# A change to a kernel

A Trainium2 kernel in raw Bass for eight cores. Each change is traced through the code before it is run; then its result is given, and at the end why.

## The inputs

From the reference program:

~~~python
kernel_name = 'mk_conv_seq_d2_conv_nchw512_594d44'
~~~

The reference program's inputs, by name, type and shape, before any split over the cores:

~~~text
x: float32 [8, 512, 32, 32]
L0_conv_w_qkv: float32 [1536, 512]
L0_conv_w_proj: float32 [512, 512]
L0_conv_gamma: float32 [512]
L0_conv_beta: float32 [512]
L1_conv_norm_w: float32 [512]
L1_conv_norm_b: float32 [512]
L1_conv_qkv_w: float32 [1536, 512]
L1_conv_qkv_b: float32 [1536]
L1_conv_proj_w: float32 [512, 512]
L1_conv_proj_b: float32 [512]
~~~

## The kernel

This version passes the check below. Parts that the changes do not touch are left out, as marked.

~~~python
import math
from contextlib import ExitStack
import concourse.bass as bass
import concourse.mybir as mybir
import numpy as np
F32 = mybir.dt.float32
F16 = mybir.dt.float16
ALU = mybir.AluOpType
ACT = mybir.ActivationFunctionType
AX = mybir.AxisListType
CORES = 8
LAYERS = 2
P = 128
HALF = 64
COLS = 512
GROUP = 64
EPS = 1e-5
WEIGHT_SCALE = 16.0
SHIFT_UNIT = 1024.0
HEADROOM = 256.0
SLOTS = 32
QK_FIRST = (3, 1, 1)
OPEN_MAX_SLOTS = (0, 4)
B_SLOTS = ((5, 12), (1, 12), (0, 12), (0, 10))
SHIFT_B = (12, 12, 12, 12)
A_SLOTS = ((15, 28), (13, 27), (13, 27))
SHIFT_A = (28, 28, 27)
# ... lines 28 to 44 stand in the diff
LAST_SUM_SLOTS = {29: (0,), 30: (1,), 31: (2, 3)}
OPEN_WEIGHT_ACTS = {6: 0, 8: 1, 11: 2, 13: 3}
# ... lines 47 to 62 left out
def build_program():
    C, N = 512, 1024
    CT = C // P
    PAIRS = CT
    MT = N // P
    NH = N // COLS
    QT = COLS // P
    PW = 3 * P
    ATT = PAIRS * SLOTS
    UNITS = ATT // MT
    RING = 4
    EXP_SCALE = float(HALF) ** -0.5 / WEIGHT_SCALE ** 2
    UNSCALE = 1.0 / WEIGHT_SCALE ** 2
# ... lines 76 to 85 left out
    for L in range(LAYERS):
        items += [("v", L, 0, 1)]
        for p in range(PAIRS):
# ... lines 89 to 92 left out
            if p:
                items += [("turn", L, p - 1, half) for half in range(NH)]
            if p < PAIRS - 1:
                items += [("v", L, p + 1, half) for half in range(2 if p < PAIRS - 2 else 1)]
        items += [("turn", L, PAIRS - 1, half) for half in range(NH)]
# ... lines 98 to 104 stand in the diff
    maxima = []
    for L in range(LAYERS):
        for part in range(2):
# ... lines 108 to 113 left out
    MAX_INDEX = {m: n for n, m in enumerate(maxima)}
# ... lines 115 to 128 left out
        first, to = B_SLOTS[p]
# ... lines 130 to 168 left out
    SIDE = [side_slots(p) for p in range(PAIRS)]
    def of_layer(L, it):
# ... lines 171 to 184 stand in the diff
    LOWS_AT = {(*at, *place): (name, k) for (at, name, _), places in zip(WEIGHT_SETS, LOW_SLOTS)
               for k, place in enumerate(places)}
    assert [LOWS_AT[at] for at in sorted(LOWS_AT)] == in_time[2 * CT:]
    with ExitStack() as ctx:
        def sb(name, shape, dt):
            return ctx.enter_context(nc.sbuf_tensor(name, shape, dt))
        def bank(name):
            return ctx.enter_context(nc.psum_tensor(name, [P, COLS], F32))
        def sem(name):
            return ctx.enter_context(nc.semaphore(name))
# ... lines 195 to 198 left out
        x_f32 = sb("x_f32", [P, CT, N], F32)
        x_hi = sb("x_hi", [P, CT, N], F16)
        x_lo = sb("x_lo", [P, CT, N], F16)
# ... lines 202 to 209 left out
        h_f32 = xy = p_f32
# ... lines 211 to 220 left out
        group_mean = sb("group_mean", [P, P], F32)
        params = sb("params", [P, 8 * CT], F32)
        no_bias = sb("no_bias", [P, 1], F32)
        qkv_bias, proj_bias = params[:, 0:3 * CT], params[:, 3 * CT:4 * CT]
        gain = (params[:, 4 * CT:5 * CT], params[:, 6 * CT:7 * CT])
        offset = (params[:, 5 * CT:6 * CT], params[:, 7 * CT:8 * CT])
# ... lines 227 to 253 stand in the diff
        next_loaded = [sem(f"next_loaded{n}") for n in range(2)]
        proj_loaded, params_loaded = sem("proj_loaded"), sem("params_loaded")
        const_step, const_ready, params_ready = sem("const_step"), sem("const_ready"), sem("params_ready")
        w_high, w_low, x_high, x_low = sem("w_high"), sem("w_low"), sem("x_high"), sem("x_low")
        x_low_pool = sem("x_low_pool")
        open_made, open_act, open_low, open_rest = sem("open_made"), sem("open_act"), sem("open_low"), sem("open_rest")
        g_made, g_high, g_free = sem("g_made"), sem("g_high"), sem("g_free")
        proj_made, act_read, dve_read = sem("proj_made"), sem("act_read"), sem("dve_read")
        q_copied = [sem(f"q_copied{h}") for h in range(2)]
        k_copied = [sem(f"k_copied{h}") for h in range(2)]
        max_made, max_read = sem("max_made"), sem("max_read")
        rows_joined = sem("rows_joined")
        shift_placed = [sem("shift_placed0"), sem("shift_placed1")]
        late_shift_placed = sem("late_shift_placed")
        s_made, p_made, p_rest, p_rest_last = sem("s_made"), sem("p_made"), sem("p_rest"), sem("p_rest_last")
# ... lines 269 to 277 stand in the diff
        out_ready, stored = sem("out_ready"), sem("stored")
# ... lines 279 to 285 left out
        def half_cols(nh):
            return slice(nh * COLS, (nh + 1) * COLS)
# ... lines 288 to 291 left out
        def proj_bank(L, ot, nh):
            first = INDEX[("turn", L, PAIRS - 1, 1)] % 2
            if nh:
                return (m_bank[0:2] + s_bank)[ot]
            return g_bank[first] if ot % 2 == 0 else g_bank[1 - first]
# ... lines 297 to 307 left out
        def bias(L, column, rows=slice(0, P)):
            return qkv_bias[rows, column:column + 1] if L else no_bias[rows, :]
        POOL_RESTS = ATT // 2 - 1
# ... lines 311 to 317 stand in the diff
            return w[:, k, pair_cols(name[2])], stage(*name[1:])[:, k, :]
        def open_part(it):
            return "qk".index(it[0]), it[1]
        @block.sync
        def _(sp):
# ... lines 323 to 326 left out
            def place_shift(L, p, h, part=None):
# ... lines 328 to 330 left out
                if part is not None:
                    t0, t1, slot = part * QT, (part + 1) * QT, 2 * part
                row = q_b[r:r + 1, p % 2, h, t0 * P:t1 * P].rearrange("o (a n) -> o a n", a=t1 - t0)
                done = late_shift_placed if part == 1 else shift_placed[h]
# ... lines 335 to 341 stand in the diff
            def load_x(k, nh):
                sp.dma_start(x_f32[:, k, half_cols(nh)], x[k * P:(k + 1) * P, half_cols(nh)]).then_inc(x_loaded[nh][k], 16)
            def load_proj(L, part):
                if part or L:
                    sp.wait_ge(w_low, W_DONE[(PROJ, L if part else L - 1), 1 if part else CT - 1])
# ... lines 347 to 394 left out
        def _(pool):
# ... lines 396 to 418 left out
            def low_parts(L):
                for j in range(POOL_RESTS):
                    u, mt = (2 * j) // MT, (2 * j) % MT
                    pool.wait_ge(p_made, L * ATT + 2 * j + 2)
                    pool.tensor_tensor(p_lo[:, u % 2, mt:mt + 2, :],
                                       p_f32[:, j % RING, :].rearrange("p (t n) -> p t n", t=2),
                                       p_hi[:, u % 2, mt:mt + 2, :], ALU.subtract).then_inc(p_rest, 1)
            def open_layer(L):
                for n, it in enumerate(open_rests):
# ... lines 428 to 435 stand in the diff
                                                 v[:, 0, 0:QT, :, 0:HALF], ALU.subtract)
                    else:
                        (which, nh), h = open_part(what), it[1]
                        upper, lower, rows = ((q_a, q_b, own(h)), (k_a, k_a, own(1 - h)))[which]
                        ins = pool.tensor_tensor(lower[rows, 0, h, half_cols(nh)], open_whole[what][own(h), :],
                                                 upper[own(h), 0, h, half_cols(nh)], ALU.subtract)
                    ins.then_inc(open_rest, 1)
                pool.wait_ge(open_rest, (L + 1) * RESTS)
            def root(n):
# ... lines 445 to 459 stand in the diff
        def _(pe):
            def qkv_terms(p, which, k, cols):
                wh, wl = w_hi[:, k, qkv_cols(p, which)], w_lo[:, k, qkv_cols(p, which)]
                return [(wh, x_hi[:, k, cols]), (wh, x_lo[:, k, cols]), (wl, x_hi[:, k, cols])]
            def v_terms(p, mt):
                rows, terms = slice(mt * P, (mt + 1) * P), []
                for k in range(CT):
                    wh, wl = w_hi[:, k, qkv_cols(p, 2)], w_lo[:, k, qkv_cols(p, 2)]
                    terms += [(x_hi[:, k, rows], wh), (x_hi[:, k, rows], wl), (x_lo[:, k, rows], wh)]
                return terms
# ... lines 470 to 496 left out
            def maximum(item):
                what, L, p, h, *rest = item
                n = MAX_INDEX[item]
                if MAX_WAIT[n] is not None:
                    pe.wait_ge(max_read, MAX_WAIT[n] + 1)
                m = m_bank[MAX_BANK[n]]
                if what == "shift":
                    pe.wait_ge(rows_joined, SHIFTS[item] + 1)
                    pe.transpose(m[:, 0:P], full_rows, ident).then_inc(max_made, 1)
                else:
                    nt, mh = rest
                    rows = slice(0, P) if p or h else own(h)
                    pe.matmul(m[:, :], q_a[rows, p % 2, h, nt * P:(nt + 1) * P], k_a[rows, p % 2, h, half_cols(mh)],
                              start=True, stop=True).then_inc(max_made, 1)
            def project(L, ot, nh, k0, k1):
                o, terms = proj_bank(L, ot, nh), proj_terms(ot, nh, 0, CT)
                for k in range(k0, k1):
                    last = pe.matmul(o[:, :], *terms[k], start=(k == 0), stop=(k == len(terms) - 1))
                if k1 == len(terms):
                    last.then_inc(proj_made, 1)
            def proj_read(L, ot, nh):
                if L:
                    pe.wait_ge(out_ready, PROJ_INDEX[ot, nh] + 1)
                else:
                    pe.wait_ge(act_read, ACT_READ["y", ot, nh])
            def turn(L, p, half):
# ... lines 523 to 529 stand in the diff
                    last = pe.transpose(g[:, j * P:(j + 1) * P], o_pair[:, half * QT + j, :], ident[:, :])
                last.then_inc(g_made, 1)
# ... lines 532 to 575 left out
            def last_sum(L, mt):
# ... lines 577 to 593 left out
                if mt == MT - 1:
                    ins.then_inc(o_made, 1)
            def open_products(L, it, k):
# ... lines 597 to 603 stand in the diff
            def open_layer(L):
                for k in range(CT):
                    pe.wait_ge(w_low, W_DONE[(QKV, L, 0), k])
                    pe.wait_ge(*x_split(L, k, 0))
                    if k == 0 and L:
                        pe.wait_ge(o_read, L * UNITS)
# ... lines 610 to 645 stand in the diff
                    a = size // 2 + (n - rest.start) * (size // 2) // len(rest)
# ... lines 647 to 688 left out
            def close(L):
# ... lines 690 to 692 left out
                pe.wait_ge(p_made, (L + 1) * ATT - 1)
                project(L, 2, 1, 0, part)
# ... lines 695 to 730 stand in the diff
        @block.scalar
        def _(act):
            def weights_high(name, k):
                target, source = weight_parts(name, k, w_hi)
                act.activation(target, source, ACT.Copy, scale=WEIGHT_SCALE).then_inc(w_high, 1)
            def later_weights(name, k):
# ... lines 737 to 740 left out
                else:
                    act.wait_ge(next_loaded[name[2] % 2], 16 * (name[2] // 2 + 1))
# ... lines 743 to 753 stand in the diff
                            source = source[:, :].rearrange("p (m h d) -> p m h d", m=QT, h=2)
                        else:
                            source = source[:, :]
                        ins = act.activation(target, source, ACT.Copy)
# ... lines 758 to 808 left out
            def copy_y(ot, nh):
                act.wait_ge(proj_made, PROJ_INDEX[ot, nh] + 1)
                act.wait_ge(x_squared, ot + 1)
# ... lines 812 to 822 stand in the diff
                    evict(("turn", L, PAIRS - 1, 1))
                    return
                for what, ot, *nh in ACT_READS:
                    if what == "turn":
                        evict(("turn", L, PAIRS - 1, 1))
                    elif what == "y":
# ... lines 829 to 839 stand in the diff
            for k in range(CT):
# ... lines 841 to 846 left out
            open_layer(0)
# ... lines 848 to 854 stand in the diff
            close(1)
        @block.vector
        def _(dve):
# ... lines 858 to 863 left out
            def qk_low(L, p, which, nh, h, source):
                upper, lower, rows = ((q_a, q_b, own(h)), (k_a, k_a, own(1 - h)))[which]
                c, cols = which * CT + p, half_cols(nh)
                return dve.scalar_tensor_tensor(out=lower[rows, p % 2, h, cols], in0=source[own(h), :],
                                                scalar=bias(L, c, own(h)), in1=upper[own(h), p % 2, h, cols],
                                                op0=ALU.add, op1=ALU.subtract)
# ... lines 870 to 905 left out
            def divide(L, u):
# ... lines 907 to 911 left out
                dve.reciprocal(recip[:, u % 2, :], o[:, :, HALF]).then_inc(o_recip, 1)
                dve.wait_ge(o_recip, U + 1)
                dve.tensor_tensor(o_pair[:, nh * QT:(nh + 1) * QT, own(h)], o[:, :, 0:HALF],
# ... lines 915 to 922 stand in the diff
                for n, (nt, mh) in enumerate(OPEN_MAXIMA[0]):
                    if n == QT:
                        low(L, *open_lows[2])
# ... lines 926 to 935 left out
            def attend(L):
                for p in range(PAIRS):
                    maxes_at, _, evictions = SIDE[p]
                    for t in range(SLOTS):
# ... lines 940 to 954 left out
                        if p == PAIRS - 1 and t == LATE_DIVIDE_SLOT:
                            divide(L, UNITS - 2)
                        for it in evictions[t]:
                            evict(of_layer(L, it))
# ... lines 959 to 964 stand in the diff
                u, j = T // MT, T // 2
                dve.wait_ge(p_made, L * ATT + T + 1)
                dve.tensor_tensor(p_lo[:, u % 2, T % MT, :], p_f32[:, j % RING, half_cols(T % 2)],
                                  p_hi[:, u % 2, T % MT, :], ALU.subtract).then_inc(p_rest_last, 1)
            def square_of_y(ot, nh):
# ... lines 970 to 988 stand in the diff
                dve.wait_ge(x1_biased, ot + 1)
                cols = half_cols(nh)
                dve.scalar_tensor_tensor(out=y[:, ot, cols], in0=proj_bank(1, ot, nh)[:, :], scalar=UNSCALE,
                                         in1=x_f32[:, ot, cols], op0=ALU.mult, op1=ALU.add).then_inc(out_ready, 1)
            def close(L):
# ... lines 994 to 997 left out
                if L:
                    for n, (ot, nh) in enumerate(PROJ_ORDER):
                        if n == 2:
# ... lines 1001 to 1011 stand in the diff
            def link(*steps):
# ... lines 1013 to 1071 stand in the diff
                dve.tensor_tensor(x_lo[:, k, cols], x_f32[:, k, cols], x_hi[:, k, cols], ALU.subtract).then_inc(x_low, 1)
            for k in range(CT):
# ... lines 1074 to 1078 left out
            dve.wait_ge(params_loaded, 16)
            dve.tensor_scalar(qkv_bias, qkv_bias, WEIGHT_SCALE, None, ALU.mult).then_inc(params_ready, 1)
# ... lines 1081 to 1100 stand in the diff
    return nc
def kernel(x, L0_conv_w_qkv, L0_conv_w_proj, L0_conv_gamma, L0_conv_beta, L1_conv_norm_w, L1_conv_norm_b,
# ... lines 1103 to 1119 left out
    cores = list(range(CORES))
# ... lines 1121 to 1123 left out
~~~

## The check

Each version is built for the chip and then run in the instruction-level simulator with its race detector on. The run must end, and the outputs must be finite and agree with the reference within bounds. A version can fail by a data race, a semaphore race, a deadlock, NaN or inf, wrong values, a read of memory that it has not written, or a refusal by the build. The simulator fills memory that was never written with NaN and refuses most reads of bytes that still belong to an earlier tile.

## Change 1, to the kernel above

~~~diff
--- before.py
+++ after.py
@@ -28,17 +28,21 @@
 TURN_SLOTS = (None, (14, 16), (13, 15), (10, 11))
 V_SLOTS = ((16, 25), (16, 30), (18, 30))
 LAST_V_SLOTS = (0, 5)
-HELD = ((0, 1), (1, 1), (0, 0))
+HELD = ((0, 1), (1, 1), (2, 0))
 HELD_SLOTS = (14, 28)
 LATE_SUM_SLOTS = {26: (0,), 27: (1,), 28: (2, 3)}
 LATE_DIVIDE_SLOT, LATE_TURN_SLOT = 29, 30
-PROJ_ORDER = ((0, 0), (1, 0), (3, 0), (2, 0), (0, 1), (1, 1), (2, 1), (3, 1))
-ACT_READS = (("y", 0, 0), ("square", 0, 0), ("y", 1, 0), ("square", 1, 0), ("turn", 1), ("y", 3, 0), ("square", 3, 0),
-             ("y", 2, 0), ("square", 2, 0), ("y", 0, 1), ("square", 0, 1), ("y", 2, 1), ("y", 1, 1), ("y", 3, 1),
+PROJ_ORDER = ((2, 0), (3, 0), (1, 0), (0, 0), (0, 1), (1, 1), (2, 1), (3, 1))
+ACT_READS = (("y", 2, 0), ("square", 2, 0), ("y", 3, 0), ("square", 3, 0), ("turn", 1), ("y", 1, 0), ("square", 1, 0),
+             ("y", 0, 0), ("square", 0, 0), ("y", 0, 1), ("square", 0, 1), ("y", 2, 1), ("y", 1, 1), ("y", 3, 1),
              ("square", 1, 1))
-DVE_READS = (("cross", 0, 0), ("cross", 1, 0), ("turn", 1), ("cross", 3, 0), ("cross", 2, 0), ("cross", 1, 1),
-             ("cross", 0, 1), ("cross", 3, 1), ("cross", 2, 1), ("square", 2, 1), ("square", 3, 1))
+DVE_READS = (("cross", 2, 0), ("cross", 3, 0), ("turn", 1), ("early",), ("cross", 1, 0), ("cross", 0, 0),
+             ("columns", 0), ("cross", 1, 1), ("cross", 0, 1), ("cross", 3, 1), ("cross", 2, 1), ("square", 2, 1),
+             ("square", 3, 1))
 CROSS_FIRST = ((1, 1), (3, 1))
+EARLY_SLOT = 28
+X1_ORDER = ((0, 0), (1, 0), (2, 0), (3, 0), (0, 1), (1, 1), (2, 1), (3, 1))
+FROM_PSUM = ((0, 0), (1, 0), (0, 1), (1, 1), (2, 1), (3, 1))
 X1_BIAS_PAIR = 1
 X1_BIAS_SLOTS = {11: 0, 13: 1, 15: 2, 17: 3}
 SUM_SLOTS = {2: 0, 3: 1, 5: 2, 7: 3}
@@ -98,7 +102,8 @@
     INDEX = {item: n for n, item in enumerate(items)}
     PROJ_INDEX = {it: n for n, it in enumerate(PROJ_ORDER)}
     ACT_READ = {it: n + 1 for n, it in enumerate(i for i in ACT_READS if i[0] != "turn")}
-    DVE_READ = {it: n + 1 for n, it in enumerate(i for i in DVE_READS if i[0] != "turn")}
+    DVE_READ = {it: n + 1 for n, it in enumerate(i for i in DVE_READS if i[0] in ("cross", "square"))}
+    X1 = {it: n + 1 for n, it in enumerate(X1_ORDER)}
     HIGHS = {item: n for n, item in enumerate(i for i in items if i[0] in ("qk", "v", "turn"))}
     OPEN_MAXIMA = ([(nt, mh) for mh in range(2) for nt in range(QT)],
                    [(nt, mh) for nt in range(QT, MT) for mh in range(2)])
@@ -171,14 +176,18 @@
         return (it[0], L, *it[1:])
     Q0, Q1, K0, K1 = ("q", 0), ("q", 1), ("k", 0), ("k", 1)
     OPEN_MADE = {it: n for n, it in enumerate([Q0, K0, K1, Q1, "v"])}
+    OPEN_MADE = [OPEN_MADE, {it: n for n, it in enumerate([Q0, K0, "v", K1, Q1])}]
     open_acts = [("high", Q0, 0), ("high", K0, 0), ("high", K0, 1), ("high", Q0, 1), ("whole", K0), ("high", K1, 0),
                  ("whole", Q0), ("high", K1, 1), ("whole", K1), ("high", Q1, 0), ("high", Q1, 1), ("whole", Q1),
                  ("high", "v"), ("whole", "v")]
-    OPEN_ACT = {it: n for n, it in enumerate(open_acts)}
+    next_acts = [i for i in open_acts if i[1] in (Q0, K0)] + [i for i in open_acts if i[1] == "v"] + \
+        [i for i in open_acts if i[1] in (K1, Q1)]
+    open_acts = [open_acts, next_acts]
+    OPEN_ACT = [{it: n for n, it in enumerate(acts)} for acts in open_acts]
     open_lows = [(Q0, 0), (K0, 0), (K1, 0)]
     open_rests = [(K0, 1), (Q0, 1), (K1, 1), (Q1, 0), (Q1, 1), "v"]
     OPEN_REST = {it: n for n, it in enumerate(open_rests)}
-    ACTS, LOWS, RESTS = len(open_acts), len(open_lows), len(open_rests)
+    ACTS, LOWS, RESTS = len(open_acts[0]), len(open_lows), len(open_rests)
     WEIGHTS = {(*at, t): (name, k) for at, name, slots in WEIGHT_SETS for k, t in enumerate(slots)}
     in_time = [((QKV, 0, p), k) for p in range(2) for k in range(CT)] + [WEIGHTS[at] for at in sorted(WEIGHTS)]
     W_DONE = {it: n + 1 for n, it in enumerate(in_time)}
@@ -227,27 +236,26 @@
         maxes = sb("maxes", [P, 2, 2, MT], F32)
         shift_rows = sb("shift_rows", [MT, 3, P], F16)
         recip = sb("recip", [P, 2, QT], F32)
-        sums0 = sb("sums0", [P, NH, 2, CT], F32)
-        sums1 = sb("sums1", [P, 2, CT], F32)
         x_sums = sb("x_sums", [P, 2, CT], F32)
-        xy_sums = sb("xy_sums", [P, NH, CT], F32)
-        xy_sum = sb("xy_sum", [P, CT], F32)
-        y_sum, plain, plain_sq, cross = (sb(name, [P, CT], F32) for name in ("y_sum", "plain", "plain_sq", "cross"))
-        mean = [sb(f"mean{n}", [P, 2, CT], F32) for n in range(2)]
-        square = [sb(f"square{n}", [P, CT], F32) for n in range(2)]
+        late = sb("late", [P, NH, 7, CT], F32)
+        early = sb("early", [P, 5, CT], F32)
+        early_mean = sb("early_mean", [P, 5, CT], F32)
+        late_mean = sb("late_mean", [P, 6, CT], F32)
+        by_gain = sb("by_gain", [P, 5, CT], F32)
+        small = [sb(f"small{n}", [P, CT], F32) for n in range(9)]
         var = [sb(f"var{n}", [P, CT], F32) for n in range(2)]
         rstd = [sb(f"rstd{n}", [P, CT], F32) for n in range(2)]
         norm_a = [sb(f"norm_a{n}", [P, CT], F32) for n in range(2)]
         norm_b = [sb(f"norm_b{n}", [P, CT], F32) for n in range(2)]
-        tmp = [sb(f"tmp{n}", [P, CT], F32) for n in range(2)]
-        delta = sb("delta", [P, CT], F32)
+        norm_a_unscaled = sb("norm_a_unscaled", [P, CT], F32)
         res_bias = sb("res_bias", [P, CT], F32)
         minus_half = sb("minus_half", [P, CT], F32)
         s_bank = [bank("s_bank0"), bank("s_bank1")]
         o_bank = [bank("o_bank0"), bank("o_bank1")]
         m_bank = [bank("m_bank0"), bank("m_bank1"), o_bank[1]]
         g_bank = [bank("g_bank0"), bank("g_bank1")]
-        open_bank = {Q0: o_bank[0], Q1: o_bank[1], K0: g_bank[0], K1: g_bank[1], "v": s_bank[1]}
+        open_bank = [{Q0: o_bank[0], Q1: o_bank[1], K0: g_bank[0], K1: g_bank[1], "v": s_bank[1]},
+                     {Q0: o_bank[0], Q1: s_bank[1], K0: g_bank[0], K1: g_bank[1], "v": o_bank[1]}]
         x_loaded = [[sem(f"x_loaded{nh}_{k}") for k in range(CT)] for nh in range(NH)]
         w_loaded = [sem(f"w_loaded{k}") for k in range(CT)]
         pair_loaded = [sem(f"pair_loaded{p}") for p in range(1, PAIRS)]
@@ -269,9 +277,10 @@
         o_made, o_recip, o_read = sem("o_made"), sem("o_recip"), sem("o_read")
         links = sem("links")
         x1_made, h_made, x1_biased = sem("x1_made"), sem("h_made"), sem("x1_biased")
+        h_made_act = sem("h_made_act")
         x_squared, x_summed = sem("x_squared"), sem("x_summed")
-        sums_ready = sem("sums_ready")
-        mean_made = [sem(f"mean_made{n}") for n in range(2)]
+        early_ready, early_made, late_ready, late_made = (sem(name) for name in ("early_ready", "early_made", "late_ready",
+                                                                                 "late_made"))
         var_ready = [sem(f"var_ready{n}") for n in range(2)]
         rstd_ready = [sem(f"rstd_ready{n}") for n in range(2)]
         norm_ready = sem("norm_ready")
@@ -311,7 +320,7 @@
         def x_split(L, k, nh):
             if L == 0:
                 return x_low, nh * CT + k + 1
-            return (x_low, NH * CT + 1 + k // 2) if k in (0, CT - 1) else (x_low_pool, k)
+            return (x_low_pool, k + 1) if nh else (x_low, NH * CT + k + 1)
         def weight_parts(name, k, w):
             if name[0] == PROJ:
                 return w[:, k, 3 * C:4 * C], proj_in[:, k % 2, :]
@@ -335,7 +344,7 @@
                 sp.dma_start(row, shift_rows[0:t1 - t0, slot, :]).then_inc(done, 16)
             def open_layer(L):
                 for what, h in ((K1, 0), (K1, 1), (Q1, 0), (Q1, 1)):
-                    sp.wait_ge(open_act, L * ACTS + OPEN_ACT[("high", what, h)] + 1)
+                    sp.wait_ge(open_act, L * ACTS + OPEN_ACT[L][("high", what, h)] + 1)
                     (copy_k if what == K1 else copy_q)(L, 0, h)
                 place_shift(L, 0, 0, 0)
                 place_shift(L, 0, 0, 1)
@@ -428,8 +437,8 @@
                     what = it if it == "v" else it[0]
                     if n:
                         pool.wait_ge(open_rest, L * RESTS + n)
-                    pool.wait_ge(open_act, L * ACTS + max(OPEN_ACT[("whole", what)],
-                                                          OPEN_ACT[("high", "v") if it == "v" else ("high", *it)]) + 1)
+                    pool.wait_ge(open_act, L * ACTS + max(OPEN_ACT[L][("whole", what)],
+                                                          OPEN_ACT[L][("high", "v") if it == "v" else ("high", *it)]) + 1)
                     if it == "v":
                         ins = pool.tensor_tensor(v[:, 0, 0:QT, :, VL:VL + HALF],
                                                  open_whole["v"].rearrange("p (m h d) -> p m h d", m=QT, h=2),
@@ -445,15 +454,18 @@
                 pool.wait_ge(var_ready[n], 1)
                 pool.tensor_tensor(rstd[n][:, :], var[n][:, :], minus_half[:, :], ALU.pow).then_inc(rstd_ready[n], 1)
             def x_rest(k):
-                pool.wait_ge(h_made, k + 1)
-                pool.wait_ge(x_high, NH * CT + k + 1)
-                pool.tensor_tensor(x_lo[:, k, :], h_f32[:, k, :], x_hi[:, k, :], ALU.subtract).then_inc(x_low_pool, 1)
+                cols = half_cols(1)
+                pool.wait_ge(h_made_act, k + 1)
+                pool.wait_ge(x_high, (NH + 1) * CT + k + 1)
+                pool.tensor_tensor(x_lo[:, k, cols], h_f32[:, k, cols], x_hi[:, k, cols], ALU.subtract)\
+                    .then_inc(x_low_pool, 1)
             open_layer(0)
             low_parts(0)
             for n in range(2):
                 root(n)
-            x_rest(1)
-            x_rest(2)
+            for k in range(CT):
+                x_rest(k)
+            pool.wait_ge(x_low_pool, CT)
             open_layer(1)
             low_parts(1)
         @block.tensor
@@ -523,7 +535,7 @@
                 item = ("turn", L, p, half)
                 claim(item)
                 if p == PAIRS - 1 and half == 1:
-                    proj_read(L, 0, 0)
+                    proj_read(L, 2, 0)
                 pe.wait_ge(o_read, L * UNITS + 4 * p + 3 + half)
                 g = bank_of(item)
                 for j in range(QT):
@@ -597,7 +609,7 @@
                 which, nh = open_part(it)
                 terms = qkv_terms(0, which, k, half_cols(nh))
                 for n, term in enumerate(terms):
-                    last = pe.matmul(open_bank[it][:, :], *term, start=(k == 0 and n == 0),
+                    last = pe.matmul(open_bank[L][it][:, :], *term, start=(k == 0 and n == 0),
                                      stop=(k == CT - 1 and n == len(terms) - 1))
                 if k == CT - 1:
                     last.then_inc(open_made, 1)
@@ -610,36 +622,43 @@
                         pe.wait_ge(*free(("turn", L - 1, PAIRS - 1, 1)))
                     for it in (Q0, K0):
                         open_products(L, it, k)
+                terms = [t for j in range(QT) for t in v_terms(0, j)]
+                run = len(terms) // QT
+                def first_values(j):
+                    for k in range(run):
+                        last = pe.matmul(open_bank[L]["v"][:, j * P:(j + 1) * P], *terms[j * run + k], start=(k == 0),
+                                         stop=(k == run - 1))
+                    if j == QT - 1:
+                        last.then_inc(open_made, 1)
+                if L:
+                    for j in range(QT):
+                        first_values(j)
                 for k in range(CT):
                     pe.wait_ge(*x_split(L, k, 1))
                     open_products(L, K1, k)
                     if k == 0:
-                        pe.wait_ge(open_act, L * ACTS + OPEN_ACT[("high", K0, 0)] + 1)
+                        pe.wait_ge(open_act, L * ACTS + OPEN_ACT[L][("high", K0, 0)] + 1)
+                    if k == 0 and L:
+                        pe.wait_ge(x1_made, len(X1_ORDER))
                     maximum(("max", L, 0, 0, *OPEN_MAXIMA[0][k]))
-                if L:
-                    pe.wait_ge(p_made, L * ATT)
-                terms = [t for j in range(QT) for t in v_terms(0, j)]
-                run, done = len(terms) // QT, 0
+                    if L and k < 2:
+                        open_products(L, Q1, k)
                 for n in range(CT + QT):
-                    if n < CT:
+                    if (0, 2)[L] <= n < CT:
                         open_products(L, Q1, n)
-                    if n == 1:
-                        pe.wait_ge(open_act, L * ACTS + OPEN_ACT[("high", K1, 0)] + 1)
-                    if 1 <= n <= QT:
-                        maximum(("max", L, 0, 0, *OPEN_MAXIMA[0][QT + n - 1]))
-                    if n >= CT:
-                        for k in range((n - CT) * run, (n - CT + 1) * run):
-                            c = k // run
-                            last = pe.matmul(open_bank["v"][:, c * P:(c + 1) * P], *terms[k], start=(k % run == 0),
-                                             stop=(k % run == run - 1))
-                last.then_inc(open_made, 1)
-                pe.wait_ge(open_act, L * ACTS + OPEN_ACT[("whole", K1)] + 1)
+                    if n == (1, 2)[L]:
+                        pe.wait_ge(open_act, L * ACTS + OPEN_ACT[L][("high", K1, 0)] + 1)
+                    if (1, 2)[L] <= n < (1, 2)[L] + QT:
+                        maximum(("max", L, 0, 0, *OPEN_MAXIMA[0][QT + n - (1, 2)[L]]))
+                    if n >= CT and not L:
+                        first_values(n - CT)
+                pe.wait_ge(open_act, L * ACTS + OPEN_ACT[L][("whole", K1)] + 1)
                 pe.wait_ge(open_low, (L + 1) * LOWS)
                 size = len(terms)
                 products(("v", L, 0, 1), 0, size // 2)
                 pe.wait_ge(const_ready, 1)
                 maximum(("shift", L, 0, 0, 0))
-                pe.wait_ge(open_act, L * ACTS + OPEN_ACT[("high", Q1, 0)] + 1)
+                pe.wait_ge(open_act, L * ACTS + OPEN_ACT[L][("high", Q1, 0)] + 1)
                 rest = range(2 * QT, 2 * MT - OPEN_MAX_SLOTS[1])
                 for n in rest:
                     maximum(("max", L, 0, 0, *OPEN_MAXIMA[1][n - 2 * QT]))
@@ -695,36 +714,34 @@
                 for mt in range(MT - 2, MT):
                     last_sum(L, mt)
                 pe.wait_ge(*free(("turn", L, PAIRS - 1, 0)))
-                project(L, 0, 0, part, whole)
-                project(L, 1, 0, 0, whole)
+                project(L, 2, 0, part, whole)
+                project(L, 3, 0, 0, whole)
                 turn(L, PAIRS - 1, 1)
+                if L == 0:
+                    early_means()
                 pe.wait_ge(p_made, (L + 1) * ATT)
                 project(L, 3, 1, 0, part)
-                proj_read(L, 1, 0)
-                project(L, 3, 0, 0, whole)
+                proj_read(L, 3, 0)
+                project(L, 1, 0, 0, whole)
                 pe.wait_ge(*free(("turn", L, PAIRS - 1, 1)))
-                project(L, 2, 0, 0, whole)
+                project(L, 0, 0, 0, whole)
                 for ot in range(CT):
                     project(L, ot, 1, part, whole)
-            def group_means(n):
-                if n == 0:
-                    pe.wait_ge(act_read, len(ACT_READ))
-                    pe.wait_ge(dve_read, len(DVE_READ))
-                else:
-                    pe.wait_ge(sums_ready, 1)
-                means = m_bank[n][:, 0:2 * CT].rearrange("p (s c) -> p s c", s=2)
-                if n == 0:
-                    for nh in range(NH):
-                        ins = pe.matmul(means, group_mean[:, :], sums0[:, nh, :, :], start=(nh == 0), stop=(nh == NH - 1))
-                else:
-                    ins = pe.matmul(means, group_mean[:, :], sums1[:, :, :], start=True, stop=True)
-                ins.then_inc(mean_made[n], 1)
+            def early_means():
+                pe.wait_ge(early_ready, 1)
+                pe.wait_ge(o_read, UNITS)
+                pe.matmul(o_bank[1][:, 0:5 * CT].rearrange("p (s c) -> p s c", c=CT), group_mean[:, :], early[:, :, :],
+                          start=True, stop=True).then_inc(early_made, 1)
+            def late_means():
+                pe.wait_ge(late_ready, 1)
+                means = o_bank[1][:, 5 * CT:11 * CT].rearrange("p (s c) -> p s c", c=CT)
+                for nh in range(NH):
+                    ins = pe.matmul(means, group_mean[:, :], late[:, nh, 1:7, :], start=(nh == 0), stop=(nh == NH - 1))
+                ins.then_inc(late_made, 1)
             open_layer(0)
             attend(0)
             close(0)
-            pe.wait_ge(max_read, MAX_INDEX[("max", 1, 0, 0, 0, 0)])
-            for n in range(2):
-                group_means(n)
+            late_means()
             open_layer(1)
             attend(1)
             close(1)
@@ -743,11 +760,11 @@
                     act.wait_ge(g_made, INDEX[("v", 0, name[2], 1)] + 1)
                 weights_high(name, k)
             def open_layer(L):
-                for n, (what, it, *h) in enumerate(open_acts):
+                for n, (what, it, *h) in enumerate(open_acts[L]):
                     if L == 0 and n in OPEN_WEIGHT_ACTS:
                         later_weights((QKV, 0, 1), OPEN_WEIGHT_ACTS[n])
-                    act.wait_ge(open_made, L * len(OPEN_MADE) + OPEN_MADE[it] + 1)
-                    source = open_bank[it]
+                    act.wait_ge(open_made, L * len(OPEN_MADE[L]) + OPEN_MADE[L][it] + 1)
+                    source = open_bank[L][it]
                     if it == "v":
                         target = open_whole["v"] if what == "whole" else v[:, 0, 0:QT, :, 0:HALF]
                         if what == "high":
@@ -812,11 +829,11 @@
                 if (ot, nh) in CROSS_FIRST:
                     act.wait_ge(dve_read, DVE_READ["cross", ot, nh])
                 act.activation(y[:, ot, half_cols(nh)], proj_bank(0, ot, nh)[:, :], ACT.Identity, scale=UNSCALE,
-                               bias=no_bias[:, :], accum_out=sums0[:, nh, 0, ot:ot + 1]).then_inc(act_read, 1)
+                               bias=no_bias[:, :], accum_out=late[:, nh, 1, ot:ot + 1]).then_inc(act_read, 1)
             def square_y(ot, nh):
                 act.wait_ge(act_read, ACT_READ["y", ot, nh])
                 act.activation(x_lo[:, ot, half_cols(nh)], y[:, ot, half_cols(nh)], ACT.Square,
-                               accum_out=sums0[:, nh, 1, ot:ot + 1]).then_inc(act_read, 1)
+                               accum_out=late[:, nh, 2, ot:ot + 1]).then_inc(act_read, 1)
             def close(L):
                 evict(("turn", L, PAIRS - 1, 0))
                 if L:
@@ -829,11 +846,15 @@
                         copy_y(ot, *nh)
                     else:
                         square_y(ot, *nh)
-            def x_round(k):
+            def x_round(k, nh):
                 act.wait_ge(norm_ready, 1)
-                act.wait_ge(x1_made, k + 1)
-                act.activation(x_hi[:, k, :], x_f32[:, k, :], ACT.Identity, scale=norm_a[1][:, k:k + 1],
-                               bias=norm_b[1][:, k:k + 1]).then_inc(x_high, 1)
+                act.wait_ge(x1_made, X1[k, nh])
+                act.activation(x_hi[:, k, half_cols(nh)], x_f32[:, k, half_cols(nh)], ACT.Identity,
+                               scale=norm_a[1][:, k:k + 1], bias=norm_b[1][:, k:k + 1]).then_inc(x_high, 1)
+            def normalise(k):
+                cols = half_cols(1)
+                act.activation(h_f32[:, k, cols], x_f32[:, k, cols], ACT.Identity, scale=norm_a[1][:, k:k + 1],
+                               bias=norm_b[1][:, k:k + 1]).then_inc(h_made_act, 1)
             def split_x(k, nh):
                 act.wait_ge(x_loaded[nh][k], 16)
                 act.activation(x_hi[:, k, half_cols(nh)], x_f32[:, k, half_cols(nh)], ACT.Copy).then_inc(x_high, 1)
@@ -848,7 +869,10 @@
             attend(0)
             close(0)
             for k in range(CT):
-                x_round(k)
+                x_round(k, 0)
+            for k in range(CT):
+                x_round(k, 1)
+                normalise(k)
             act.wait_ge(params_ready, 1)
             open_layer(1)
             attend(1)
@@ -915,8 +939,8 @@
                                   recip[:, u % 2, :].unsqueeze(2).to_broadcast([P, QT, HALF]), ALU.mult)\
                     .then_inc(o_read, 1)
             def low(L, it, h):
-                dve.wait_ge(open_act, L * ACTS + OPEN_ACT[("high", it, h)] + 1)
-                qk_low(L, 0, *open_part(it), h, open_bank[it]).then_inc(open_low, 1)
+                dve.wait_ge(open_act, L * ACTS + OPEN_ACT[L][("high", it, h)] + 1)
+                qk_low(L, 0, *open_part(it), h, open_bank[L][it]).then_inc(open_low, 1)
             def open_layer(L):
                 for it, h in open_lows[0:2]:
                     low(L, it, h)
@@ -959,6 +983,8 @@
                         if L == 0 and p == X_SUM_PAIR and t in X_SUM_SLOTS:
                             k = X_SUM_SLOTS[t]
                             dve.tensor_reduce(x_sums[:, 0, k:k + 1], x_f32[:, k, :], AX.X, ALU.add).then_inc(x_summed, 1)
+                        if L == 0 and p == PAIRS - 1 and t == EARLY_SLOT:
+                            early_terms()
                         if (L, p, t, 2) in LOWS_AT:
                             weights_low(*LOWS_AT[L, p, t, 2])
             def last_rest(L, T):
@@ -970,19 +996,19 @@
                 dve.wait_ge(act_read, ACT_READ["y", ot, nh])
                 cols = half_cols(nh)
                 dve.scalar_tensor_tensor(out=x_lo[:, ot, cols], in0=y[:, ot, cols], scalar=1.0, in1=y[:, ot, cols], op0=ALU.mult, op1=ALU.mult,
-                                         accum_out=sums0[:, nh, 1, ot:ot + 1])
+                                         accum_out=late[:, nh, 2, ot:ot + 1])
                 dve.engine_nop().then_inc(dve_read, 1)
             def x_times_y(ot, nh):
                 cols = half_cols(nh)
                 if (ot, nh) in CROSS_FIRST:
                     dve.wait_ge(proj_made, PROJ_INDEX[ot, nh] + 1)
-                    source, scale = proj_bank(0, ot, nh)[:, :], UNSCALE
+                    source = proj_bank(0, ot, nh)[:, :]
                 else:
                     dve.wait_ge(act_read, ACT_READ["y", ot, nh])
-                    source, scale = y[:, ot, cols], 1.0
-                dve.scalar_tensor_tensor(out=x_hi[:, ot, cols], in0=source, scalar=scale,
-                                         in1=x_f32[:, ot, cols], op0=ALU.mult, op1=ALU.mult,
-                                         accum_out=xy_sums[:, nh, ot:ot + 1])
+                    source = y[:, ot, cols]
+                dve.scalar_tensor_tensor(out=x_hi[:, ot, cols], in0=x_f32[:, ot, cols], scalar=offset[0][:, ot:ot + 1],
+                                         in1=source, op0=ALU.add, op1=ALU.mult,
+                                         accum_out=late[:, nh, 0, ot:ot + 1])
                 dve.engine_nop().then_inc(dve_read, 1)
             def finish(ot, nh):
                 dve.wait_ge(proj_made, CT * NH + PROJ_INDEX[ot, nh] + 1)
@@ -1001,11 +1027,16 @@
                             evict(("turn", L, PAIRS - 1, 1))
                         finish(ot, nh)
                     return
-                for what, ot, *nh in DVE_READS:
+                for what, *at in DVE_READS:
+                    ot, nh = at[0] if at else 0, at[1:]
                     if what == "turn":
                         evict(("turn", L, PAIRS - 1, 1))
                     elif what == "cross":
                         x_times_y(ot, *nh)
+                    elif what == "early":
+                        early_variance()
+                    elif what == "columns":
+                        late_columns(ot)
                     else:
                         square_of_y(ot, *nh)
             chain = [0]
@@ -1013,59 +1044,122 @@
                 for ins in steps:
                     ins.then_inc(links, 1)
                 chain[0] += len(steps)
-                dve.wait_ge(links, chain[0])
-            def variance(n):
-                dve.wait_ge(mean_made[n], 1)
-                means = m_bank[n][:, 0:2 * CT].rearrange("p (s c) -> p s c", s=2)
-                link(dve.tensor_copy(mean[n][:, :, :], means))
-                link(dve.tensor_tensor(square[n][:, :], mean[n][:, 0, :], mean[n][:, 0, :], ALU.mult))
-                dve.scalar_tensor_tensor(out=var[n][:, :], in0=mean[n][:, 1, :], scalar=EPS, in1=square[n][:, :],
-                                         op0=ALU.add, op1=ALU.subtract).then_inc(var_ready[n], 1)
-            def factors0():
-                a, off, t = norm_a[0][:, :], norm_b[0][:, :], tmp[0][:, :]
-                ys, sv, sq, cr = y_sum[:, :], plain[:, :], plain_sq[:, :], cross[:, :]
-                total = sums1[:, 0, :]
+                return chain[0]
+            def need(n):
+                dve.wait_ge(links, n)
+            def small_one(n):
+                return small[n][:, :]
+            def early_terms():
+                gamma, beta, one_x = by_gain[:, 1, :], offset[0][:, :], x_sums[:, 0, :]
+                plain, counts = early[:, 0, :], early[:, 1, :]
+                both, scaled = small_one(0), small_one(1)
                 dve.wait_ge(x_squared, CT)
                 dve.wait_ge(x_summed, CT)
-                dve.wait_ge(act_read, len(ACT_READ))
-                dve.wait_ge(dve_read, len(DVE_READ))
-                link(dve.tensor_tensor(ys, sums0[:, 0, 0, :], sums0[:, 1, 0, :], ALU.add),
-                     dve.tensor_tensor(sq, sums0[:, 0, 1, :], sums0[:, 1, 1, :], ALU.add),
-                     dve.tensor_tensor(xy_sum[:, :], xy_sums[:, 0, :], xy_sums[:, 1, :], ALU.add))
+                link(dve.tensor_copy(gamma, gain[0][:, :]), dve.tensor_copy(by_gain[:, 2, :], gain[0][:, :]))
+                link(dve.scalar_tensor_tensor(out=plain, in0=beta, scalar=float(N), in1=one_x, op0=ALU.mult, op1=ALU.add))
+                need(link(dve.tensor_scalar(counts, gain[0][:, :], float(N), None, ALU.mult)))
+                for ot in range(CT):
+                    factor = UNSCALE if (ot, 1) in CROSS_FIRST else 1.0
+                    link(dve.tensor_scalar(by_gain[:, 0, ot:ot + 1], gain[0][:, ot:ot + 1], factor, None, ALU.mult))
+                link(dve.tensor_tensor(by_gain[:, 3, :], gamma, gamma, ALU.mult),
+                     dve.tensor_tensor(by_gain[:, 4, :], gamma, gamma, ALU.mult),
+                     dve.tensor_tensor(early[:, 3, :], gamma, plain, ALU.mult),
+                     dve.tensor_tensor(early[:, 4, :], gamma, counts, ALU.mult))
+                need(link(dve.tensor_tensor(both, one_x, plain, ALU.add)))
+                need(link(dve.tensor_tensor(scaled, both, beta, ALU.mult)))
+                dve.tensor_tensor(early[:, 2, :], x_sums[:, 1, :], scaled, ALU.add).then_inc(early_ready, 1)
+            def early_variance():
+                em = early_mean
+                dve.wait_ge(early_made, 1)
+                need(link(dve.tensor_copy(em[:, :, :], o_bank[1][:, 0:5 * CT].rearrange("p (s c) -> p s c", c=CT))))
+                need(link(dve.tensor_tensor(small_one(0), em[:, 0, :], em[:, 0, :], ALU.mult)))
+                link(dve.scalar_tensor_tensor(out=small_one(8), in0=em[:, 2, :], scalar=EPS, in1=small_one(0),
+                                              op0=ALU.add, op1=ALU.subtract))
+            def late_columns(nh):
+                first = 0 if nh else 1
+                if nh == 0:
+                    dve.wait_ge(act_read, max(ACT_READ[what, ot, 0] for what in ("y", "square") for ot in range(CT)))
+                    dve.wait_ge(dve_read, max(DVE_READ["cross", ot, 0] for ot in range(CT)))
+                else:
+                    dve.wait_ge(act_read, len(ACT_READ))
+                    dve.wait_ge(dve_read, len(DVE_READ))
+                link(dve.tensor_tensor(late[:, nh, 3:5, :], late[:, nh, 0:2, :], by_gain[:, first:first + 2, :], ALU.mult))
+                ins = dve.tensor_tensor(late[:, nh, 5:7, :], late[:, nh, 1:3, :], by_gain[:, 3:5, :], ALU.mult)
+                if nh:
+                    ins.then_inc(late_ready, 1)
+                else:
+                    link(ins)
+            def residual(ot, nh):
+                cols, a = half_cols(nh), norm_a[0]
+                source = y[:, ot, cols]
+                if (ot, nh) in FROM_PSUM:
+                    source, a = proj_bank(0, ot, nh)[:, :], norm_a_unscaled
+                dve.scalar_tensor_tensor(out=x_f32[:, ot, cols], in0=source, scalar=a[:, ot:ot + 1],
+                                         in1=x_f32[:, ot, cols], op0=ALU.mult, op1=ALU.add).then_inc(x1_made, 1)
+            def factors():
+                means = o_bank[1][:, 5 * CT:11 * CT].rearrange("p (s c) -> p s c", c=CT)
+                m1, s1, m_cross, m_gain, m_gain2, m_square = (late_mean[:, n, :] for n in range(6))
+                x_mean, counts, _, x_gain, counts2 = (early_mean[:, n, :] for n in range(5))
+                sq, t1, t3, t4, u, w1, z, inverse, c0 = (small_one(n) for n in range(9))
+                a, b = norm_a[0][:, :], norm_b[0][:, :]
+                dve.wait_ge(late_made, 1)
+                need(link(dve.tensor_copy(late_mean[:, :, :], means)))
+                first = link(dve.tensor_tensor(sq, m1, m1, ALU.mult))
+                second = link(dve.tensor_tensor(t1, m1, counts, ALU.mult), dve.tensor_tensor(t3, m1, x_gain, ALU.mult),
+                              dve.tensor_tensor(t4, m1, counts2, ALU.mult))
+                need(first)
+                dve.scalar_tensor_tensor(out=var[0][:, :], in0=s1, scalar=EPS, in1=sq, op0=ALU.add, op1=ALU.subtract)\
+                    .then_inc(var_ready[0], 1)
+                need(second)
+                third = link(dve.tensor_tensor(u, m_gain, t1, ALU.subtract), dve.tensor_tensor(w1, m_cross, t3, ALU.subtract),
+                             dve.scalar_tensor_tensor(out=z, in0=m_gain2, scalar=-2.0, in1=t4, op0=ALU.mult, op1=ALU.add))
+                dve.wait_ge(var_ready[0], 1)
+                link(dve.reciprocal(inverse, var[0][:, :]))
+                need(third)
+                fourth = link(dve.tensor_tensor(t4, z, m1, ALU.mult), dve.tensor_tensor(t1, u, u, ALU.mult),
+                              dve.tensor_tensor(t3, x_mean, u, ALU.mult))
+                need(fourth)
+                fifth = link(dve.tensor_tensor(t4, m_square, t4, ALU.add), dve.tensor_tensor(w1, w1, t3, ALU.subtract))
+                need(fifth)
+                need(link(dve.tensor_tensor(t4, t4, t1, ALU.subtract)))
+                need(link(dve.tensor_tensor(t4, inverse, t4, ALU.mult)))
+                sixth = link(dve.tensor_tensor(t4, t4, c0, ALU.add))
                 dve.wait_ge(rstd_ready[0], 1)
-                link(dve.tensor_tensor(a, rstd[0][:, :], gain[0][:, :], ALU.mult))
-                link(dve.tensor_tensor(t, mean[0][:, 0, :], a, ALU.mult),
-                     dve.tensor_tensor(sv, ys, a, ALU.mult),
-                     dve.tensor_tensor(sq, sq, a, ALU.mult))
-                link(dve.tensor_tensor(off, offset[0][:, :], t, ALU.subtract),
-                     dve.tensor_tensor(sv, sv, x_sums[:, 0, :], ALU.add),
-                     dve.scalar_tensor_tensor(out=sq, in0=xy_sum[:, :], scalar=2.0, in1=sq, op0=ALU.mult, op1=ALU.add))
-                link(dve.scalar_tensor_tensor(out=total, in0=off, scalar=float(N), in1=sv, op0=ALU.mult, op1=ALU.add),
-                     dve.tensor_tensor(sq, sq, a, ALU.mult),
-                     dve.tensor_tensor(res_bias[:, :], off, proj_bias[:, :], ALU.add))
-                link(dve.tensor_tensor(cr, total, sv, ALU.add),
-                     dve.tensor_tensor(sq, sq, x_sums[:, 1, :], ALU.add))
-                link(dve.tensor_tensor(cr, cr, off, ALU.mult))
-                dve.tensor_tensor(sums1[:, 1, :], sq, cr, ALU.add).then_inc(sums_ready, 1)
-            def residual(ot):
-                dve.scalar_tensor_tensor(out=x_f32[:, ot, :], in0=y[:, ot, :], scalar=norm_a[0][:, ot:ot + 1],
-                                         in1=x_f32[:, ot, :], op0=ALU.mult, op1=ALU.add).then_inc(x1_made, 1)
-            def factors1():
-                a = norm_a[1][:, :]
-                ins = dve.tensor_tensor(delta[:, :], mean[1][:, 0, :], norm_b[0][:, :], ALU.subtract)
+                need(sixth)
+                seventh = link(dve.tensor_tensor(t1, rstd[0][:, :], w1, ALU.mult))
+                eighth = link(dve.tensor_tensor(a, rstd[0][:, :], gain[0][:, :], ALU.mult),
+                              dve.tensor_tensor(u, rstd[0][:, :], u, ALU.mult),
+                              dve.scalar_tensor_tensor(out=norm_a_unscaled[:, :], in0=rstd[0][:, :], scalar=UNSCALE,
+                                                       in1=gain[0][:, :], op0=ALU.mult, op1=ALU.mult))
+                need(seventh)
+                dve.scalar_tensor_tensor(out=var[1][:, :], in0=t1, scalar=2.0, in1=t4, op0=ALU.mult, op1=ALU.add)\
+                    .then_inc(var_ready[1], 1)
+                need(eighth)
+                ninth = link(dve.tensor_tensor(sq, m1, a, ALU.mult), dve.tensor_tensor(u, u, x_mean, ALU.add))
+                residual(*X1_ORDER[0])
+                need(ninth)
+                tenth = link(dve.tensor_tensor(b, offset[0][:, :], sq, ALU.subtract))
+                need(tenth)
+                eleventh = link(dve.tensor_tensor(u, b, u, ALU.subtract))
+                link(dve.tensor_tensor(res_bias[:, :], b, proj_bias[:, :], ALU.add))
+                need(eleventh)
+                need(link(dve.tensor_tensor(u, u, gain[1][:, :], ALU.mult)))
                 dve.wait_ge(rstd_ready[1], 1)
-                link(ins, dve.tensor_tensor(a, rstd[1][:, :], gain[1][:, :], ALU.mult))
-                link(dve.tensor_tensor(tmp[1][:, :], delta[:, :], a, ALU.mult))
-                link(dve.tensor_tensor(norm_b[1][:, :], offset[1][:, :], tmp[1][:, :], ALU.subtract))
-                dve.engine_nop().then_inc(norm_ready, 1)
+                twelfth = link(dve.tensor_tensor(z, rstd[1][:, :], u, ALU.mult))
+                link(dve.tensor_tensor(norm_a[1][:, :], rstd[1][:, :], gain[1][:, :], ALU.mult))
+                need(twelfth)
+                dve.tensor_tensor(norm_b[1][:, :], z, offset[1][:, :], ALU.add).then_inc(norm_ready, 1)
+                dve.wait_ge(norm_ready, 1)
             def normalise(ot):
-                dve.wait_ge(x1_made, ot + 1)
-                dve.tensor_scalar(h_f32[:, ot, :], x_f32[:, ot, :], norm_a[1][:, ot:ot + 1], norm_b[1][:, ot:ot + 1],
+                cols = half_cols(0)
+                dve.wait_ge(x1_made, X1[ot, 0])
+                dve.tensor_scalar(h_f32[:, ot, cols], x_f32[:, ot, cols], norm_a[1][:, ot:ot + 1], norm_b[1][:, ot:ot + 1],
                                   ALU.mult, ALU.add).then_inc(h_made, 1)
             def x_rest(k):
+                cols = half_cols(0)
                 dve.wait_ge(h_made, k + 1)
                 dve.wait_ge(x_high, NH * CT + k + 1)
-                dve.tensor_tensor(x_lo[:, k, :], h_f32[:, k, :], x_hi[:, k, :], ALU.subtract).then_inc(x_low, 1)
+                dve.tensor_tensor(x_lo[:, k, cols], h_f32[:, k, cols], x_hi[:, k, cols], ALU.subtract).then_inc(x_low, 1)
             def x_rest_half(k, nh):
                 cols = half_cols(nh)
                 dve.wait_ge(x_high, nh * CT + k + 1)
@@ -1081,20 +1175,22 @@
             open_layer(0)
             attend(0)
             close(0)
-            variance(0)
-            factors0()
-            residual(0)
-            variance(1)
-            residual(1)
-            factors1()
+            late_columns(1)
+            factors()
             normalise(0)
+            residual(*X1_ORDER[1])
+            x_rest(0)
             normalise(1)
-            x_rest(0)
-            residual(2)
-            residual(3)
+            residual(*X1_ORDER[2])
+            x_rest(1)
             normalise(2)
+            residual(*X1_ORDER[3])
+            x_rest(2)
             normalise(3)
-            x_rest(CT - 1)
+            residual(*X1_ORDER[4])
+            x_rest(3)
+            for at in X1_ORDER[5:]:
+                residual(*at)
             open_layer(1)
             attend(1)
             close(1)
~~~

### Trace

1. The diff in order.
   - Constants: third `HELD` entry becomes (2,0); `PROJ_ORDER`, `ACT_READS`, `DVE_READS` reordered; `EARLY_SLOT`, `X1_ORDER`, `FROM_PSUM` added.
   - Tables: `DVE_READ` filtered, `X1` added; `OPEN_MADE`, `OPEN_ACT`, `open_acts` become per-layer lists.
   - Buffers: `late`, `early`, `early_mean`, `late_mean`, `by_gain`, `small`, `norm_a_unscaled` replace the sums; `open_bank` is per layer (layer 1: Q1 in `s_bank[1]`, v in `o_bank[1]`).
   - Semaphores: `h_made_act`, `early_ready`, `early_made`, `late_ready`, `late_made` replace `sums_ready` and `mean_made`.
   - `x_split`, SP and Pool waits, Pool `x_rest`: the x split goes by column halves.
   - PE: `open_layer` computes v early in layer 1; `close` reordered; `early_means` and `late_means` added.
   - ACT: accumulators move to `late`; `x_round` by half; `normalise` for half 1.
   - DVE: new statistics algebra, residual by half from PSUM, new tail order.

2. Space. Removed per partition: 64+32+32+16+64+64+32+32+16 = 352 bytes. Added: 224+80+80+96+80+144+16 = 720. Growth is 368 bytes, plus two semaphores net; the totals lie in lines left out.

3. Does the new projection order deadlock or overwrite a bank? `proj_bank` puts (2,0) and (0,0) in `g_bank[first]`, (3,0) and (1,0) in the other. PE projects (2,0), (3,0); `turn` half 1 reuses `g_bank[first]` after `proj_read(L, 2, 0)`. In layer 0 that is ACT's `y` (2,0), its first read. `project(L, 1, 0…)` follows `proj_read(L, 3, 0)`, and (0,0) follows the turn's `free`. Completion order is (2,0),(3,0),(1,0),(0,0), then the nh=1 row, matching `PROJ_ORDER`. In layer 1 `out_ready` 1 and 2 are (2,0) and (3,0), finished before DVE's turn eviction at n == 2. No cycle.

4. Early statistics: does every wait precede what it needs? `early_terms` runs in pair 3, slot 28, and waits `x_squared` and `x_summed`; it ends with `early_ready`. PE waits `early_ready` and `o_read` of UNITS = 128/8 = 16, which the preceding turn also requires (12+3+1). It writes `o_bank[1]` columns 0:20. DVE's "early" entry comes after its turn, and PE's `early_means` after PE's turn, so neither waits on the other in a circle. The producers of `x_squared` are left out.

5. Late columns. Among layer-0 ACT reads without the turn, all nh=0 entries are numbers 1 to 8; the last is `square` (0,0). DVE waits that and its four crosses before `late_columns(0)`. Then cross (1,1) and (3,1) read PSUM, and ACT's `CROSS_FIRST` waits make its reads of those banks follow. `late_columns(1)` waits for all reads. PE then multiplies `late[:, nh, 1:7, :]`: rows 1, 2 from accumulators, 3:5 and 5:7 from DVE. Every row is written, before `late_ready`. `start` in `late_means` clears bits, not data, and early columns were copied out before.

6. Is the algebra the same value? Cross sums (x+β)·y; with `by_gain` row 0 carrying `UNSCALE` only for (1,1) and (3,1). For nh=0 rows 1:3 are γ, γ; for nh=1 rows 0:2 are factor·γ, γ. Early rows give E[x+β], E[γ], E[(x+β)²], E[γ(x+β)], E[γ²]. Then u = E[γ(y−m)], w1 = E[γ(x+β)(y−m)], z·m + `m_square` = E[γ²(y−m)²]. Variance = c0 + 2r(w1 − E[x+β]u) + r²(… − u²), with `inverse` standing for r². Mean is E[x+β]+ru, and `norm_b[1]` = r1·γ1·(b − mean)+β1. Since `residual` adds only a·y, this agrees.

7. Are the link counts safe? `need(first)` can wait while later links are in flight. All come from DVE, whose queue the Trainium skill (PSUM page) calls strict FIFO, so the count is reached by the intended increments. t4, t1 and t3 are overwritten only after `need(third)`; `c0` was linked in `early_variance`, under a smaller count than later needs. `norm_a[1]` is issued before the increment of `norm_ready`, on which DVE and ACT wait.

8. Residual from PSUM. (0,0), (1,0) stay in g banks, (0..3,1) in m0, m1, s0, s1. Each instruction has one PSUM tensor input, legal on DVE. Scale: PSUM sources take `norm_a_unscaled` (with `UNSCALE`), y sources `norm_a[0]`; `need(eighth)` covers both.

9. Who overwrites those banks? Layer-1 K0 in `g_bank[0]` starts after `x_low` 9, from `x_rest(0)`, issued after residuals (0,0) and (1,0). For (1,0) the order rests on DVE's FIFO queue. K1 needs `x_low_pool` 1, hence `x_high` 13, hence `x1_made` 5. The first maximum and Q1 in `s_bank[1]` follow `x1_made` 8. v in `o_bank[1]` follows all four K0/Q0 rounds, long after DVE copied the means.

10. Split by halves. x_high is 8 after layer 0, 9..12 for half 0, 13..16 for half 1; DVE waits `NH * CT + k + 1`, Pool `(NH + 1) * CT + k + 1`. `normalise` on ACT raises `h_made_act` after each `x_round(k, 1)`. ACT writes `h_f32`, alias of `p_f32`, only after `norm_ready`, which depends on Pool's `rstd_ready`, issued after `low_parts(0)`. x_lo scratch squares end before `late_ready`.

11. Opening order in layer 1. PE makes Q0, K0, v, K1, Q1, as `OPEN_MADE[1]` says; ACT reads Q0/K0, v, K1, Q1. v rows below 512 need only half 0. PE's wait for high K1,0 is at n == 2, after K1 is complete; four maxima follow. DVE's `low` for K1 comes after four maxima, which need only K0. No circle. Could ACT's earlier `open_whole` writes hit `h_f32` while Pool still reads half 1? The allocation of `open_whole` is left out, so no fault is shown. The choice of `MAX_BANK`, which could put a maximum on v's `o_bank[1]`, is also left out.

12. Does Q1 leave `s_bank[1]` before scores? Q1's last ACT read is number 14 of 14, as v's was; Pool's Q1 rests wait for it. The exact score wait is left out.

13. Weighing: no printed line shows a fault. The riskiest new access is the PSUM residual of (1,0) in a bank that K1 retakes, closed by `pe.wait_ge(*x_split(L, k, 0))` on an `x_low` increment issued after that residual. What remains is a possible race in unseen aliasing. The forecast is a pass.

Verdict before the run: it passes the check (chance of passing: 77 in 100).

### Result

The version passed the check.

## Why change 1 passed

A near version failed with a data race:

~~~text
RaceCondition: Serialization hazard (Pool instruction with Q7 core 4 reading SBUF partitions 64-79 then Pool instruction with Q7 core 0 reading SBUF partitions 64-79): the earlier instruction is Pool instruction #103 and engine Pool is only synchronized with Pool instructions through #99 when the current instruction issues; two Q7 cores both reading, or both writing, the same 16 SBUF partitions at the same time can corrupt data and hang the Pool engine (seen on trn2 hardware). Make the Pool engine wait for the earlier instruction's completion before it issues the current one.
Earlier instruction:
[cut]
~~~

From that version to this one:

~~~diff
--- before.py
+++ after.py
@@ -466,4 +466,5 @@
             for k in range(CT):
                 x_rest(k)
+            pool.wait_ge(x_low_pool, CT)
             open_layer(1)
             low_parts(1)
~~~

The easiest place to break is Pool's passage from the new half-width `x_rest` into `open_layer(1)`. The four `x_rest(k)` subtractions run on full-height tiles, so core 4 serves partitions 64-79. The q and k rests in Pool's `open_layer` take operands at `own(h)`; with `own` presumably the 64-row half of head h (its definition is left out), an instruction whose operand starts at partition 64 has its core 0 on partitions 64-79. That is the pair of cores in the message.

The waits inside `x_rest`, on `h_made_act` and `x_high`, name ACT's work and say nothing about Pool's own `x_rest` subtractions. In `open_layer` the wait `pool.wait_ge(open_rest, L * RESTS + n)` stands under `if n:`, so the first rest has none. Its `open_act` wait does not cover every subtraction either: the near run had Pool synchronized only through #99 while #103 was still open, a gap of four, which matches the four subtractions; #103 is likely the last.

`pool.wait_ge(x_low_pool, CT)` waits for all four increments of `x_low_pool`, so every subtraction has completed before the first rest issues. The rule comes from the message; the Trainium skill's GPSIMD page adds that consecutive Pool instructions are no barrier between cores.

On a chip. No chip run of this version is shown, and a pass in the simulator leaves that open.

The trace in hindsight. The forecast was right, but the trace missed the place where the near version broke. Step 10 followed Pool's `x_rest` through `x_high`, `h_made_act` and aliasing and never asked whether Pool's next instruction waits for it; step 13 named as riskiest the residual of (1,0), not this. Step 1 passed over the added wait. Step 2 holds: five semaphores are added (`h_made_act` and the four early/late ones) against three removed, so "two semaphores net" stands, and its byte sums 352 and 720 recount too. Steps 2, 4, 11 and 12 met left-out lines; the pass settles their doubts about `MAX_BANK`, `open_whole` and the score wait for the simulator only.

To carry over. When a change alters which Pool instructions run back to back, check that Pool waits for the earlier one's completion wherever the start partitions of their operands differ, since different Q7 cores may then touch the same 16 partitions.
